# A change to a kernel

A Trainium2 kernel in raw Bass. Each change is traced through the code before it is run; then its result is given, and at the end why.

## The inputs

The reference program's inputs, by name, type and shape:

~~~text
x: float32 [6250, 256]
src: int32 [106250]
dst: int32 [106250]
L0_gnn_W1: float32 [256, 256]
L0_gnn_b1: float32 [256]
L0_gnn_W2: float32 [256, 256]
L0_gnn_b2: float32 [256]
L0_mix_Wq: float32 [256, 256]
L0_mix_Wkv: float32 [512, 256]
L0_mix_Wproj: float32 [256, 256]
L0_mix_bproj: float32 [256]
L0_ffn_router_w: float32 [32, 256]
L0_ffn_router_b: float32 [32]
L0_ffn_W1: float32 [32, 256, 64]
L0_ffn_b1: float32 [32, 64]
L0_ffn_W2: float32 [32, 64, 256]
L0_ffn_b2: float32 [32, 256]
~~~

## The kernel

This version passes the check below. Parts that the changes do not touch are left out, as marked.

~~~python
from contextlib import ExitStack
import concourse.bass as bass
from concourse import mybir
ALU = mybir.AluOpType
ACT = mybir.ActivationFunctionType
F32 = mybir.dt.float32
I32 = mybir.dt.int32
U32 = mybir.dt.uint32
N, D = 6250, 256
NB, NS = 125, 50
E = 106250
GC = 15
NG = 56
GE = 128 * GC
EC = NG * GC
NI = NS // 2
NW = NI * GC
QP = NG // 2
# ... lines 19 to 30 stand in the diff
    if isinstance(value, int) and value <= 0:
        return
    eng.wait_ge(sem, value)
def run(eng, n, stages, peel=4):
    lag = max(l for l, _ in stages)
    half = (n - peel) // 2
    def static(step):
        for l, work in stages:
            if 0 <= step - l < n:
                work(step - l, (step - l) % 2)
    for step in range(peel):
        static(step)
    with eng.Fori(0, half) as i:
        for u in range(2):
            for l, work in stages:
# ... lines 46 to 53 stand in the diff
        def sem(name):
            return ctx.enter_context(nc.semaphore(name))
        ps = ctx.enter_context(nc.psum_tensor("ps", [128, 8, 512], F32))
        x_sb = sb("x_sb", [NB, NS, D])
# ... lines 58 to 63 stand in the diff
        phase = ExitStack()
        def pb(name, shape, dt=F32):
            return phase.enter_context(nc.sbuf_tensor(name, shape, dt))[:]
        src_i = pb("src_i", [128, EC], I32)
        dst_i = pb("dst_i", [128, EC], I32)
        sf, df, tf = pb("sf", [128, EC]), pb("df", [128, EC]), pb("tf", [128, EC])
        bi = pb("bi", [128, EC], I32)
# ... lines 71 to 82 stand in the diff
        pre = [pb(f"pre{k}", [128, NW], BF16) for k in range(2)]
        prod = [pb(f"prod{k}", [128, NW]) for k in range(2)]
        vals = [pb(f"vals{k}", [128, GC, 2, NI], BF16) for k in range(2)]
# ... lines 86 to 90 left out
        agg_sb = pb("agg_sb", [NB, NS, D + 1])
# ... lines 92 to 97 left out
        bias = pb("bias", [128, D])
# ... lines 99 to 133 left out
        agg2 = pb("agg2", [NB, NS, D + 1])
        src2 = pb("src2", [128, EC], I32)
        dst2 = pb("dst2", [128, EC], I32)
        srcf = pb("srcf", [128, EC])
        nodes = pb("nodes", [128, PASS, NB])
        ixb = pb("ixb", [128, 2, UN // 2], U32)
        grow = pb("grow", [128, UN, D + 1])
        oneh = pb("oneh", [128, 2, PASS * NB])
# ... lines 142 to 168 stand in the diff
        p_b, pe_tr, a_xt, a_xt2, pe_kv, pe_yz = sem("p_b"), sem("pe_tr"), sem("a_xt"), sem("a_xt2"), sem("pe_kv"), sem("pe_yz")
        v_km, a_kx, v_kf, a_v, a_y, v_base, pe_cx = (sem(n) for n in ("v_km", "a_kx", "v_kf", "a_v", "a_y", "v_base", "pe_cx"))
        y_out, v_cx, v_bd, pe_ct, v_ct, pe_m, v_m = (sem(n) for n in ("y_out", "v_cx", "v_bd", "pe_ct", "v_ct", "pe_m", "v_m"))
        pe_q, v_qm, a_qx, v_qf, pe_dn, v_dn, v_rc, v_qs, pe_at, v_at = (sem(n) for n in (
            "pe_q", "v_qm", "a_qx", "v_qf", "pe_dn", "v_dn", "v_rc", "v_qs", "pe_at", "v_at"))
# ... lines 174 to 184 stand in the diff
            "r_oh", "r_pre", "pe_rk", "r_prod", "r_r", "r_ohr", "p_val", "pe_rt", "a_rv", "r_ready"))
        w_ix, a_hi, v_lo, v_o, pe_a, a_cn, pe_d, v_cm, v_cr, v_ev, x1_ready = (sem(n) for n in (
            "w_ix", "a_hi", "v_lo", "v_o", "pe_a", "a_cn", "pe_d", "w_cm", "w_cr", "v_ev", "x1_ready"))
        p_one, b_rc, b_x1, q_c = sem("p_one"), sem("b_rc"), sem("b_x1"), sem("q_c")
        w_in = [sem(f"w_in{k}") for k in range(4)]
# ... lines 190 to 195 stand in the diff
            last = E - (NG - 1) * GE
            rows = last // GC
            for t, w in ((t_src, src), (t_dst, dst)):
                eng.dma_start(t[:, 0:(NG - 1) * GC].rearrange("p (g c) -> p g c", c=GC),
                              w[0:(NG - 1) * GE].rearrange("(g p c) -> p g c", p=128, c=GC)).then_inc(done, 16)
                eng.dma_start(t[0:rows, (NG - 1) * GC:EC],
                              w[(NG - 1) * GE:(NG - 1) * GE + rows * GC].rearrange("(p c) -> p c", c=GC)).then_inc(done, 16)
                eng.dma_start(t[rows:rows + 1, (NG - 1) * GC:(NG - 1) * GC + last - rows * GC],
# ... lines 204 to 213 stand in the diff
                sp.dma_start(t[:], w.rearrange("(c p) o -> p c o", p=128)).then_inc(s_w, 16)
            sp.dma_start(bias_sb[:], bias3.rearrange("a d -> () a d").to_broadcast([128, 3, D])).then_inc(s_w, 16)
            for k in range(5):
                sp.wait_ge(a_y, 10 * (k + 1))
# ... lines 218 to 231 stand in the diff
                    sp.dma_start(o_v[a:b, 10 * k:10 * k + 10], x_sb[a:b, 10 * k:10 * k + 10]).then_inc(f_out, 16)
            sp.wait_ge(f_out, 160)
        @block.gpsimd
# ... lines 235 to 240 stand in the diff
            gp.memset(ones_f[:], 1.0).then_inc(q_c, 1)
            gp.memset(restart[:], 1.0).then_inc(q_c, 1)
            gp.memset(mhalf[:], -0.5).then_inc(q_c, 1)
            gp.wait_ge(q_c, 6)
            for m in (ident, ident_b):
                gp.affine_select(out=m[:], in_=m[:], compare_op=ALU.not_equal, fill=1.0, base=0,
                                 pattern=[[-1, 128]], channel_multiplier=1).then_inc(q_c, 1)
            gp.affine_select(out=before[:], in_=before[:], compare_op=ALU.is_gt, fill=0.0, base=0,
                             pattern=[[1, 128]], channel_multiplier=-1).then_inc(q_c, 1)
            gp.memset(restart[:].rearrange("p (i c) -> p i c", c=GC)[:, :, 0:1], 0.0).then_inc(q_c, 1)
            for t, pattern, base, mult in ((iota_b, [[1, 256]], 1, 0), (iota_r, [[1, 128]], 0, 0),
                                           (iota_i, [[1, NI]], 0, 0), (pcol, [[1, 1]], 0, 1)):
                gp.iota(t[:], pattern, base=base, channel_multiplier=mult, allow_small_or_imprecise_dtypes=True).then_inc(q_c, 1)
            def values(g, par):
                gp.wait_ge(r_oh, g + 1)
                wait(gp, pe_rt, g - 1)
                hot = ohI[par][:].rearrange("p (i c) -> p c i", c=GC)
                for k, t in enumerate((vd, vs)):
# ... lines 259 to 264 stand in the diff
            gp.memset(vv[:], 1.0).then_inc(s_id, 1)
            gp.wait_ge(s_id, 2)
            gp.affine_select(out=hm0[:].rearrange("p (a b) -> p a b", b=DH), in_=hm0[:].rearrange("p (a b) -> p a b", b=DH),
                             compare_op=ALU.is_ge, fill=0.0, base=0,
                             pattern=[[-DH, 128 // DH], [0, DH]], channel_multiplier=1).then_inc(s_id, 1)
            gp.wait_ge(s_id, 3)
            gp.affine_select(out=hmask[:].rearrange("p (a b) -> p a b", b=DH), in_=hm0[:].rearrange("p (a b) -> p a b", b=DH),
                             compare_op=ALU.is_ge, fill=0.0, base=DH - 1,
                             pattern=[[DH, 128 // DH], [0, DH]], channel_multiplier=-1).then_inc(s_id, 1)
            def add_bias(s, par):
                gp.wait_ge(v_ag, s + 1)
                gp.sem_inc(alone_gp, 1)
                gp.tensor_scalar(ve[:, par:par + 1], mv[:, par, 1:2], EPS, None, ALU.add).then_inc(p_ve, 1)
                gp.wait_ge(p_ve, s + 1)
                gp.tensor_tensor(rs[:, par:par + 1], ve[:, par:par + 1], mhalf[0:NB], ALU.pow).then_inc(v_rs, 1)
                gp.wait_ge(v_xn, s + 1)
                gp.tensor_tensor(x_sb[:, s, :], x_sb[:, s, :], bias[0:NB], ALU.add).then_inc(p_b, 1)
            gp.wait_ge(v_bias, 2)
            run(gp, NS, [(0, add_bias)])
            gp.wait_ge(y_out, 160)
            gp.wait_ge(v_at, G)
# ... lines 286 to 301 stand in the diff
                gp.memset(grow[:], 1.0).then_inc(s_c, 1)
                gp.iota(nodes[:], [[1, PASS], [NS, NB]], base=0, channel_multiplier=0,
                        allow_small_or_imprecise_dtypes=True).then_inc(s_c, 1)
# ... lines 305 to 307 left out
                def gather(it, j, first):
                    for hf in range(2):
                        if not first:
                            for k in range(UN // 2):
                                gp.wait_ge(g_in[hf * UN // 2 + k], it * 16)
                        gp.tensor_copy(ixb[:, hf, :], dst2[:, bass.ds(j * UN + hf * (UN // 2), UN // 2)]).then_inc(p_ix, 1)
                        gp.wait_ge(p_ix, it * 2 + hf + 1)
                        for k in range(UN // 2):
                            kk = hf * (UN // 2) + k
                            if not first:
                                gp.wait_ge(pe_e, it * UN - (UN - kk - 1))
                            gp.sem_inc(alone_gp, 1)
                            gp.indirect_dma_start(grow[:, kk, 0:D], None, y_table,
                                                  bass.IndirectOffsetOnAxis(ap=ixb[:, hf, k:k + 1], axis=0)
                                                  ).then_inc(g_in[kk], 16)
                STEPS = EC // UN
                gather(0, 0, True)
                with gp.Fori(1, STEPS) as j:
                    gather(j, j, False)
                with gp.Fori(1, NS // PASS) as r:
# ... lines 328 to 346 stand in the diff
                act.wait_ge(pe_rt, g + 1)
                act.copy(routed[:, :, :, bass.ds(g, 1)].rearrange("p k i a -> p k (i a)"),
                         ps[:, 2 + par, 0:2 * NI].rearrange("p (k i) -> p k i", k=2)).then_inc(a_rv, 1)
            run(act, NG, [(0, store_slots)])
            act.wait_ge(r_fit, 1)
            act.wait_ge(s_id, 4)
            def xt_copy(s, par):
                act.wait_ge(pe_tr, s + 1)
                wait(act, pe_yz, s - 1)
                act.copy(xt[:, par], ps[:, par, 0:250].rearrange("p (c n) -> p c n", c=2)).then_inc(a_xt, 1)
                act.copy(xnT[:, :, bass.ds(s * NB, NB)], ps[:, par, 0:250].rearrange("p (c n) -> p c n", c=2)).then_inc(a_xt2, 1)
            def kv_act(s, par):
                act.wait_ge(pe_kv, s + 1)
                wait(act, pe_cx, s - 1)
# ... lines 361 to 363 left out
                act.copy(agg_sb[:, s, 0:D], ps[0:NB, 4 + par, 0:D]).then_inc(a_y, 1)
                act.wait_ge(v_km, s + 1)
                wait(act, v_kf, s - 1)
# ... lines 367 to 373 left out
            def high(q):
                for t in range(2):
                    k = (2 * q + t) % 4 if isinstance(q, int) else t
                    act.wait_ge(w_in[k], 16 * ((2 * q + t) // 4 + 1))
                    act.copy(y_hi[:, 2 * q + t, 0:D], raw[:, k, :]).then_inc(a_hi, 1)
            def counts(n, par):
                act.wait_ge(pe_a, n + 1)
                wait(act, pe_d, n - 1)
                act.copy(cnt_T[par][:].rearrange("p t h n -> p (t h n)"), ps[:, par, :]).then_inc(a_cn, 1)
            act.wait_ge(v_at, G)
            fast = act.value_load(fits[0:1, 0:1], min_val=0, max_val=1)
            with act.If(fast == 1):
# ... lines 386 to 389 left out
                for q in range(QP - 2, QP):
                    counts(q, q % 2)
# ... lines 392 to 411 stand in the diff
            pe.wait_ge(r_v, 1)
            pe.matmul(ps[:, 4, 0:NG], ones_f[0:1, :], df[0:1, :].rearrange("p (g c) -> p g c", c=GC)[:, :, 0:1].rearrange("p g a -> p (g a)"),
                      start=True, stop=True).then_inc(pe_base, 1)
            def ranks(g, par):
                pe.wait_ge(r_pre, g + 1)
                wait(pe, r_prod, g - 1)
                total = pre[par][:].rearrange("p (i c) -> p i c", c=GC)[:, :, GC - 1:GC].to_broadcast([128, NI, GC])
                pe.matmul(ps[:, par, 0:NW], before[:], total, start=True, stop=False)
                pe.matmul(ps[:, par, 0:NW], ident_b[:], pre[par][:], start=False, stop=True).then_inc(pe_rk, 1)
            def route(g, par):
                pe.wait_ge(r_ohr, g + 1)
                pe.wait_ge(p_val, g * 2 + 2)
                wait(pe, a_rv, g - 1)
                for c in range(GC):
                    mm = pe.matmul(ps[:, 2 + par, 0:2 * NI], ohr[par][:, c, :], vals[par][:, c].rearrange("p k i -> p (k i)"),
                                   start=(c == 0), stop=(c == GC - 1))
                mm.then_inc(pe_rt, 1)
# ... lines 429 to 435 left out
            def tr(s, par):
                pe.wait_ge(v_xn, s + 1)
                wait(pe, a_xt2, s - 1)
                for c in range(2):
                    mm = pe.transpose(ps[:, par, c * NB:(c + 1) * NB], xn[:, par, c * 128:(c + 1) * 128], ident[0:NB, 0:NB])
                mm.then_inc(pe_tr, 1)
            def kvyz(s, par):
# ... lines 443 to 445 left out
                for c in range(2):
                    mm = pe.matmul(ps[0:NB, 2 + par, :], xt[:, par, c, :], wkv_sb[:, c, :], start=(c == 0), stop=(c == 1))
# ... lines 448 to 450 left out
                for c in range(2):
                    mm = pe.matmul(ps[0:NB, 4 + par, :], xt[:, par, c, :], wyz_sb[:, c, :], start=(c == 0), stop=(c == 1))
                mm.then_inc(pe_yz, 1)
            def context(s, par):
                pe.wait_ge(v_kf, s + 1)
                pe.wait_ge(a_v, s + 1)
                for c in range(2):
                    mm = pe.matmul(ps[:, 6 + c, 0:129], kf[:, par, c * 128:(c + 1) * 128], vv[:, par, c * 129:(c + 1) * 129],
# ... lines 459 to 464 left out
            for c in range(2):
                mm = pe.transpose(ps[:, 0, c * 128:(c + 1) * 128], cbd[:, c, :], ident[:])
            mm.then_inc(pe_ct, 1)
            pe.wait_ge(v_ct, 1)
            for c in range(2):
                mm = pe.matmul(ps[:, 1, c * 256:(c + 1) * 256], cbdT[:, c, :], wp_sb[:, c, :], start=True, stop=True)
            mm.then_inc(pe_m, 1)
            def q(g, par):
# ... lines 473 to 476 left out
                for o in range(2):
                    for c in range(2):
                        mm = pe.matmul(ps[:, 2 + par, o * 250:(o + 1) * 250], wq_sb[:, c, o * 128:(o + 1) * 128],
                                       xnT[:, c, bass.ds(g * 250, 250)], start=(c == 0), stop=(c == 1))
                mm.then_inc(pe_q, 1)
            def den(g, par):
                pe.wait_ge(v_qf, g + 1)
                wait(pe, v_dn, g - 1)
                for o in range(2):
                    mm = pe.matmul(ps[:, 4 + par, o * 250:(o + 1) * 250], ksb[:, o, :], qf[par][:, o * 250:(o + 1) * 250],
                                   start=True, stop=True)
                mm.then_inc(pe_dn, 1)
            def att(g, par):
                pe.wait_ge(v_qs, g + 1)
                wait(pe, v_at, g - 1)
                for t in range(2):
                    for o in range(2):
                        mm = pe.matmul(ps[0:NB, 6 + par, t * 256:(t + 1) * 256],
# ... lines 495 to 499 left out
            def count(n, buf, par):
                pe.wait_ge(v_o, n + 1)
                wait(pe, a_cn, n - 1)
                for t in range(2):
                    mm = pe.matmul(ps[:, par, t * 256:(t + 1) * 256], oht[:, buf, t, :], ohs[:, buf, t, :], start=True, stop=True)
                mm.then_inc(pe_a, 1)
            def add_up(n, q, par, first, last):
                pe.wait_ge(a_cn, n + 1)
                for t in range(2):
                    g = q * 2 + t
                    for h in range(2):
                        w = cnt_T[par][:, t, h, 0:NB + 1]
                        pe.matmul(ps[0:NB + 1, 2 + h, 0:D + 2], w, y_hi[:, g, :], start=(first and t == 0), stop=False)
                        mm = pe.matmul(ps[0:NB + 1, 2 + h, 0:D], w, y_lo[:, g, :], start=False, stop=(last and t == 1))
                mm.then_inc(pe_d, 1)
            def block_sums(i, n0, windows):
# ... lines 516 to 527 left out
                with pe.Fori(1, QP // 4) as m:
                    for u in range(4):
                        count(n0 + m * 4 + u, u, u % 2)
                        if windows:
                            pe.wait_ge(v_lo, m * 8 + u * 2)
# ... lines 533 to 540 left out
            def edges(it, first, last):
                for k in range(UN):
                    pe.wait_ge(g_in[k], it * 16 + 16)
                    pe.wait_ge(v_oh, it * UN + k + 1)
                    for c in range(PASS):
                        mm = pe.matmul(ps[0:NB, c, 0:D + 1], oneh[:, k % 2, c * NB:(c + 1) * NB], grow[:, k, :],
                                       start=(first and k == 0), stop=(last and k == UN - 1), skip_group_check=True)
                    mm.then_inc(pe_e, 1)
# ... lines 549 to 595 stand in the diff
            def then(ins):
                steps[0] += 1
                ins.then_inc(r_v, 1)
                v.wait_ge(r_v, steps[0])
            v.wait_ge(r_ld, 96)
            then(v.tensor_copy(df[:], dst_i[:]))
            then(v.tensor_copy(sf[:], src_i[:]))
            then(v.tensor_scalar(tf[:], sf[:], -(NS - 1) / 2, 1.0 / NS, ALU.add, ALU.mult))
            then(v.tensor_copy(bi[:], tf[:]))
# ... lines 605 to 712 left out
            def base(g, par):
# ... lines 714 to 732 left out
            def means(i):
# ... lines 734 to 738 left out
                for h in range(2):
                    last = v.scalar_tensor_tensor(x_sb[:, i * 2 + h, :], ps[0:NB, 2 + h, 0:D], cr[:, h:h + 1], x_sb[:, i * 2 + h, :],
# ... lines 741 to 756 left out
            with v.If(fast == 0):
# ... lines 758 to 760 left out
                STEPS = EC // UN
                def hot(it, j):
                    for k in range(UN):
# ... lines 764 to 773 stand in the diff
                    v.wait_ge(pe_e, r * STEPS * UN + STEPS * UN)
# ... lines 775 to 780 stand in the diff
                v.reciprocal(rc[:], rc0[:]).then_inc(b_rc, 1)
                v.wait_ge(b_rc, 2)
                with v.Fori(0, NS) as t:
# ... lines 784 to 823 stand in the diff
    import concourse.bacc as bacc
    from concourse.bass_utils import run_bass_kernel_spmd as launch
    a = {k: np.asarray(v) for k, v in inputs.items()}
    lay = {
        "x": a["x"], "src": a["src"], "dst": a["dst"],
        "wkv": a["L0_mix_Wkv"].T, "wyz": np.concatenate([a["L0_gnn_W2"].T, a["L0_gnn_W1"].T], 1),
# ... lines 830 to 837 stand in the diff
    for name, v in lay.items():
        v = np.ascontiguousarray(v)
        arrays[f"in_{name}"] = v
        args.append(nc.dram_tensor(f"in_{name}", v.shape, mybir.dt.from_np(v.dtype), kind="ExternalInput").ap())
    args.append(nc.dram_tensor("out_0", _OUT[0], F32, kind="ExternalOutput").ap())
# ... lines 843 to 845 left out
~~~

## The check

Each version is built for the chip and then run in the instruction-level simulator with its race detector on. The run must end, and the outputs must be finite and agree with the reference within bounds. A version can fail by a data race, a semaphore race, a deadlock, NaN or inf, wrong values, a read of memory that it has not written, or a refusal by the build. The simulator fills memory that was never written with NaN and refuses most reads of bytes that still belong to an earlier tile. The race detector takes semaphore waits and drains, with what follows from them, as order. Queue order serves between TensorE's matmuls and transposes, except in the row-tile case below; on another engine it does not order a compute instruction's write after an earlier compute instruction's read, whatever the distance. It also counts as data races, when nothing orders them, two engines on one PSUM bank and 32-partition quadrant, reads included; two matmuls from different row tiles of one tiling mode into one bank and quadrant; and two Pool instructions in which different Q7 cores both read or both write the same 16 partitions, the cores being counted from each operand's start partition. A wait on an engine's compute instruction covers its earlier compute instructions. Most reads of SBUF or PSUM bytes last written under another tensor's name are refused, padding included.

## Change 1, to the kernel above

~~~diff
--- before.py
+++ after.py
@@ -19,12 +19,13 @@
 RING = 4
 HEADS, DH = 8, 32
 NE, H = 32, 64
-JH = NE * H // 128
+TT = 82
+CH = TT // 2
+RG = 10
 G = NS // 2
 PASS = 5
 UN = 8
 EPS = 1e-5
-BIG = 1e30
 BF16 = mybir.dt.bfloat16
 F32R = mybir.dt.float32r
 def wait(eng, sem, value):
@@ -46,8 +47,25 @@
                 work(i * 2 + (peel + u - l), (peel + u - l) % 2)
     for step in range(peel + 2 * half, n + lag):
         static(step)
+def run4(eng, n, stages, peel=8):
+    lag = max(l for l, _ in stages)
+    turns = (n - peel) // 4
+    def static(step):
+        for l, work in stages:
+            if 0 <= step - l < n:
+                work(step - l, (step - l) % 4, (step - l) // 4)
+    for step in range(peel):
+        static(step)
+    with eng.Fori(0, turns) as i:
+        for u in range(peel, peel + 4):
+            for l, work in stages:
+                work(i * 4 + (u - l), (u - l) % 4, i + (u - l) // 4)
+    for step in range(peel + 4 * turns, n + lag):
+        static(step)
 def gps_layer(nc, x, src, dst, wkv, wyz, wq, wproj, bias3, rw, rb, w1, b1, w2, b2, out):
     y_table = nc.dram_tensor("y_table", [N, D], F32).ap()
+    tokens_in = nc.dram_tensor("tokens_in", [TT * 128, D], F32).ap()
+    tokens_out = nc.dram_tensor("tokens_out", [TT * 128, D], F32).ap()
     with ExitStack() as ctx:
         def sb(name, shape, dt=F32):
             return ctx.enter_context(nc.sbuf_tensor(name, shape, dt))
@@ -58,6 +76,8 @@
         routed = sb("routed", [128, 2, NI, NG])
         ident = sb("ident", [128, 128])
         mhalf = sb("mhalf", [128, 1])
+        before = sb("before", [128, 128], BF16)
+        pcol = sb("pcol", [128, 1])
         iota_b = sb("iota_b", [128, 256], BF16)
         window_ix = sb("window_ix", [128, NG], U32)
         fits = sb("fits", [1, 1], I32)
@@ -71,12 +91,11 @@
         bf, tile_f, blk, vs, vd = (pb(n, [128, EC]) for n in ("bf", "tile_f", "blk", "vs", "vd"))
         valid = pb("valid", [128, EC])
         base_f = pb("base_f", [128, NG])
-        pcol = pb("pcol", [128, 1])
+        zeros = pb("zeros", [128, D])
         win_f = pb("win_f", [128, NG])
         iota_i = pb("iota_i", [128, NI])
         iota_r = pb("iota_r", [128, 128], BF16)
         restart = pb("restart", [128, NW], BF16)
-        before = pb("before", [128, 128], BF16)
         ident_b = pb("ident_b", [128, 128], BF16)
         ones_f = pb("ones_f", [128, 128])
         ohI = [pb(f"ohI{k}", [128, NW], BF16) for k in range(2)]
@@ -142,27 +161,44 @@
         rc = pb("rc", [NB, NS])
         rc0 = pb("rc0", [NB, NS])
         phase.close()
-        w1_sb = pb("w1_sb", [128, 2, NE * H])
-        w2_sb = pb("w2_sb", [128, JH, D])
-        hs = pb("hs", [128, JH, 250])
-        off0 = pb("off0", [NE, NE * H])
+        w1_sb = pb("w1_sb", [128, 2, NE, H])
+        w2_sb = pb("w2_sb", [H + 1, NE, D + 1])
+        b1_sb = pb("b1_sb", [H, NE])
         rw_sb = pb("rw_sb", [128, 2, NE])
         rb_sb = pb("rb_sb", [128, NE])
-        b1_sb = pb("b1_sb", [128, JH])
-        b2_sb = pb("b2_sb", [NE, D])
-        iota_e = pb("iota_e", [128, NE])
-        xfT = pb("xfT", [128, 2, 2, NB])
-        lg = pb("lg", [NB, 2, NE])
-        mx = pb("mx", [NB, 2, 8])
-        mi = pb("mi", [NB, 2, 8], U32)
-        mf = pb("mf", [NB, 2, 1])
-        oe = pb("oe", [NB, 2, NE])
-        oeT = pb("oeT", [NE, 2, NB])
         fst = pb("fst", [NB, 2, 6])
-        fmv = pb("fmv", [NB, 2, 2])
-        frs = pb("frs", [NB, 2])
+        fmv = pb("fmv", [NB, NS, 2])
+        frs = pb("frs", [NB, NS])
         fve = pb("fve", [NB, 2])
-        fxf = pb("fxf", [NB, 2, D])
+        fxf = pb("fxf", [NB, 2, 2, D])
+        xfT = pb("xfT", [128, 2, 2, 250])
+        lg = pb("lg", [NB, NS, NE])
+        hot_e = pb("hot_e", [NB, NS, NE])
+        best = pb("best", [NB, NS])
+        falling = pb("falling", [NB, NE])
+        oe = pb("oe", [NB, NE, NS])
+        oe2 = pb("oe2", [NB, NE, NS])
+        place = pb("place", [NB, NE, NS])
+        fresh = pb("fresh", [NB, NE, NS])
+        mine = pb("mine", [NB, NE], BF16)
+        ones_b = pb("ones_b", [128, 128], BF16)
+        tiles_f, tiles_to, tiles_from = (pb(n, [128, NE]) for n in ("tiles_f", "tiles_to", "tiles_from"))
+        tiles_i = pb("tiles_i", [128, NE], I32)
+        one_e = pb("one_e", [128, NE])
+        shift = pb("shift", [NB, NE])
+        below = pb("below", [128, NE])
+        expert_f = pb("expert_f", [128, 1])
+        tile_expert = pb("tile_expert", [1, 128], I32)
+        slot_f = pb("slot_f", [NB, NS])
+        slot_u = pb("slot_u", [NB, NS], U32)
+        slot_ix = pb("slot_ix", [NB, 2, RG // 2], U32)
+        rows = pb("rows", [NB, RG, D])
+        xs = pb("xs", [128, 4, 2, D])
+        xsT = pb("xsT", [128, 2, 2, 2, 128])
+        w1_x = pb("w1_x", [128, 4, 2, H])
+        w2_x = pb("w2_x", [H + 1, 4, D + 1])
+        hT = pb("hT", [H + 1, 2, 2, 128])
+        ys = pb("ys", [128, 4, 2, D])
         phase.close()
         s_in, s_w, s_id, s_c = sem("s_in"), sem("s_w"), sem("s_id"), sem("s_c")
         v_bias, v_st, v_ag, v_rs, v_xn = sem("v_bias"), sem("v_st"), sem("v_ag"), sem("v_rs"), sem("v_xn")
@@ -174,11 +210,17 @@
         s_e, v_e, p_ix, p_z, v_sub, v_oh, pe_e, pe_pass, v_agg = (sem(n) for n in (
             "s_e", "v_e", "p_ix", "p_z", "v_sub", "v_oh", "pe_e", "pe_pass", "v_agg"))
         g_in = [sem(f"g_in{k}") for k in range(UN)]
-        s_f, p_ve, p_k = sem("s_f"), sem("p_ve"), sem("p_k")
-        f_c, f_rc, f_x1, f_st, f_ag, f_rs, f_xf = (sem(n) for n in ("f_c", "f_rc", "f_x1", "f_st", "f_ag", "f_rs", "f_xf"))
-        f_tr, f_xt, f_lg, f_lb, f_mx, f_ix, f_if, f_oh, f_ot, f_os, f_h, f_hs, f_o, f_r, f_y = (sem(n) for n in (
-            "f_tr", "f_xt", "f_lg", "f_lb", "f_mx", "f_ix", "f_if", "f_oh", "f_ot", "f_os", "f_h", "f_hs", "f_o", "f_r", "f_y"))
-        f_out = sem("f_out")
+        p_ve, p_k = sem("p_ve"), sem("p_k")
+        s_rt, s_ew, f_st, f_ag, f_rs, f_xf, f_tr, f_xt, f_lg, f_lb = (sem(n) for n in (
+            "s_rt", "s_ew", "f_st", "f_ag", "f_rs", "f_xf", "f_tr", "f_xt", "f_lg", "f_lb"))
+        z_out, f_oe, f_oe2, f_cnt, pe_cnt, f_ecol, pe_ecol, f_te, f_slot = (sem(n) for n in (
+            "z_out", "f_oe", "f_oe2", "f_cnt", "pe_cnt", "f_ecol", "pe_ecol", "f_te", "f_slot"))
+        p_sx, f_row, pe_xs, a_xs, p_wx, pe_hid, v_hid, pe_ys, a_ys, f_y, f_out = (sem(n) for n in (
+            "p_sx", "f_row", "pe_xs", "a_xs", "p_wx", "pe_hid", "v_hid", "pe_ys", "a_ys", "f_y", "f_out"))
+        sc_out = [sem(f"sc_out{k}") for k in range(RG)]
+        re_in = [sem(f"re_in{k}") for k in range(RG)]
+        xs_in = [sem(f"xs_in{k}") for k in range(4)]
+        ys_out = [sem(f"ys_out{k}") for k in range(4)]
         alone_v, alone_gp = sem("alone_v"), sem("alone_gp")
         r_ld, r_pad, r_v, pe_base, r_fit, pe_fit = (sem(n) for n in ("r_ld", "r_pad", "r_v", "pe_base", "r_fit", "pe_fit"))
         r_oh, r_pre, pe_rk, r_prod, r_r, r_ohr, p_val, pe_rt, a_rv, r_ready = (sem(n) for n in (
@@ -190,6 +232,8 @@
         x_v = x.rearrange("(b s) d -> b s d", s=NS)
         y_v = y_table.rearrange("(b s) d -> b s d", s=NS)
         o_v = out.rearrange("(b s) d -> b s d", s=NS)
+        in_v = tokens_in.rearrange("(t p) d -> p t d", p=128)
+        out_v = tokens_out.rearrange("(t p) d -> p t d", p=128)
         HALVES = ((0, 112), (112, NB))
         block = ctx.enter_context(nc.Block())
         def load_edges(eng, t_src, t_dst, done):
@@ -204,10 +248,14 @@
                               w[(NG - 1) * GE + rows * GC:E].rearrange("(p c) -> p c", p=1)).then_inc(done, 16)
         @block.sync
         def _(sp):
-            sp.wait_ge(r_pad, 2)
+            sp.wait_ge(r_pad, 3)
             load_edges(sp, src_i, dst_i, r_ld)
             for a, b in HALVES:
                 sp.dma_start(x_sb[a:b], x_v[a:b]).then_inc(s_in, 16)
+            for k in range(2):
+                sp.dma_start(tokens_in.rearrange("(p t) d -> p (t d)", t=TT)[:, k * CH * D:(k + 1) * CH * D].rearrange("p (a d) -> p a d", d=D),
+                             zeros[:].rearrange("p (a d) -> p a d", a=1).to_broadcast([128, CH, D])).then_inc(z_out, 16)
+            sp.wait_ge(z_out, 32)
             sp.wait_ge(r_fit, 1)
             sp.wait_ge(a_rv, NG)
             for k, (t, w) in enumerate(((wkv_sb, wkv), (wyz_sb, wyz), (wq_sb, wq), (wp_sb, wproj))):
@@ -218,14 +266,22 @@
                 for a, b in HALVES:
                     sp.dma_start(y_v[a:b, 10 * k:10 * k + 10], agg_sb[a:b, 10 * k:10 * k + 10, 0:D]).then_inc(y_out, 16)
             sp.wait_ge(x1_ready, 1)
+            sp.dma_start(rw_sb[:], rw.rearrange("(c p) o -> p c o", p=128)).then_inc(s_rt, 16)
+            sp.dma_start(rb_sb[:], rb.rearrange("n -> () n").to_broadcast([128, NE])).then_inc(s_rt, 16)
             for c in range(2):
-                sp.dma_start(w1_sb[:, c].rearrange("p (e h) -> p e h", e=NE),
-                             w1[:, c * 128:(c + 1) * 128].rearrange("e p h -> p e h")).then_inc(s_f, 16)
-            sp.dma_start(w2_sb, w2.rearrange("(j p) d -> p j d", p=128)).then_inc(s_f, 16)
-            sp.dma_start(rw_sb[:], rw.rearrange("(c p) o -> p c o", p=128)).then_inc(s_f, 16)
-            sp.dma_start(rb_sb[:], rb.rearrange("n -> () n").to_broadcast([128, NE])).then_inc(s_f, 16)
-            sp.dma_start(b1_sb[:], b1).then_inc(s_f, 16)
-            sp.dma_start(b2_sb[:], b2).then_inc(s_f, 16)
+                sp.dma_start(w1_sb[:, c], w1[:, c * 128:(c + 1) * 128].rearrange("e p h -> p e h")).then_inc(s_ew, 16)
+            sp.dma_start(w2_sb[0:H, :, 0:D], w2.rearrange("e h d -> h e d")).then_inc(s_ew, 16)
+            sp.dma_start(w2_sb[H:H + 1, :, 0:D], b2.rearrange("e d -> () e d")).then_inc(s_ew, 16)
+            sp.dma_start(b1_sb[:], b1).then_inc(s_ew, 16)
+            def load(c, k, r):
+                wait(sp, pe_xs, c - 3)
+                sp.dma_start(xs[:, k], in_v[:, bass.ds(c * 2, 2)]).then_inc(xs_in[k], 16)
+            def store(c, k, r):
+                sp.wait_ge(a_ys, c + 1)
+                sp.dma_start(out_v[:, bass.ds(c * 2, 2)], ys[:, k]).then_inc(ys_out[k], 16)
+            for k in range(RG):
+                sp.wait_ge(sc_out[k], 16 * NS // RG)
+            run4(sp, CH, [(0, load), (3, store)])
             for k in range(5):
                 sp.wait_ge(f_y, 10 * (k + 1))
                 for a, b in HALVES:
@@ -235,6 +291,7 @@
         def _(gp):
             gp.memset(src_i[:], -1).then_inc(r_pad, 1)
             gp.memset(dst_i[:], 0).then_inc(r_pad, 1)
+            gp.memset(zeros[:], 0.0).then_inc(r_pad, 1)
             gp.memset(ident[:], 0.0).then_inc(q_c, 1)
             gp.memset(ident_b[:], 0.0).then_inc(q_c, 1)
             gp.memset(before[:], 1.0).then_inc(q_c, 1)
@@ -259,6 +316,7 @@
                     col = t[:, bass.ds(g * GC, GC)].rearrange("p (c a) -> p c a", a=1).to_broadcast([128, GC, NI])
                     gp.tensor_tensor(vals[par][:, :, k, :], hot, col, ALU.mult).then_inc(p_val, 1)
             run(gp, NG, [(0, values)])
+            gp.wait_ge(z_out, 32)
             gp.wait_ge(r_fit, 1)
             gp.wait_ge(a_rv, NG)
             gp.memset(hm0[:], 1.0).then_inc(s_id, 1)
@@ -286,16 +344,19 @@
             fast = gp.value_load(fits[0:1, 0:1], min_val=0, max_val=1)
             with gp.If(fast == 1):
                 gp.memset(y_hi[:, :, D:D + 2].bitcast(F32), 1.0).then_inc(p_one, 1)
-                with gp.Fori(0, NG // 4) as j:
+                def windows(j):
                     for k in range(4):
-                        gp.wait_ge(w_in[k], j * 16)
+                        wait(gp, w_in[k], j * 16)
                     gp.tensor_copy(wix[:, 0, :], window_ix[:, bass.ds(j * 4, 4)]).then_inc(w_ix, 1)
                     gp.wait_ge(w_ix, j + 1)
                     for k in range(4):
-                        gp.wait_ge(v_lo, j * 4)
+                        wait(gp, v_lo, j * 4)
                         gp.sem_inc(alone_gp, 1)
                         gp.indirect_dma_start(raw[:, k, :], None, y_table,
                                               bass.IndirectOffsetOnAxis(ap=wix[:, 0, k:k + 1], axis=0)).then_inc(w_in[k], 16)
+                windows(0)
+                with gp.Fori(1, NG // 4) as j:
+                    windows(j)
             with gp.If(fast == 0):
                 gp.memset(src2[:], -1).then_inc(s_c, 1)
                 gp.memset(dst2[:], 0).then_inc(s_c, 1)
@@ -328,19 +389,68 @@
                     with gp.Fori(0, STEPS) as j:
                         gather(r * STEPS + j, j, False)
             gp.wait_ge(x1_ready, 1)
-            gp.memset(off0[:], 0.0).then_inc(p_k, 1)
-            gp.iota(iota_e[:], [[1, NE]], base=0, channel_multiplier=0, allow_small_or_imprecise_dtypes=True).then_inc(p_k, 1)
-            gp.wait_ge(p_k, 2)
-            gp.affine_select(out=off0[:].rearrange("p (a b) -> p a b", b=H), in_=off0[:].rearrange("p (a b) -> p a b", b=H),
-                             compare_op=ALU.is_equal, fill=-BIG, base=0,
-                             pattern=[[-1, NE], [0, H]], channel_multiplier=1).then_inc(p_k, 1)
-            with gp.Fori(0, G) as g:
+            gp.memset(w2_sb[H:H + 1, :, D:D + 1], 1.0).then_inc(p_k, 1)
+            gp.memset(hT[H:H + 1], 1.0).then_inc(p_k, 1)
+            gp.memset(one_e[:], 1.0).then_inc(p_k, 1)
+            gp.memset(ones_b[:], 1.0).then_inc(p_k, 1)
+            gp.memset(fresh[:], 1.0).then_inc(p_k, 1)
+            gp.iota(falling[:], [[-1, NE]], base=NE, channel_multiplier=0, allow_small_or_imprecise_dtypes=True).then_inc(p_k, 1)
+            gp.wait_ge(p_k, 6)
+            gp.memset(fresh[:, :, 0:1], 0.0).then_inc(p_k, 1)
+            gp.wait_ge(s_ew, 80)
+            gp.tensor_copy(w2_sb[0:H, :, D:D + 1].rearrange("p e a -> p (e a)"), b1_sb[:]).then_inc(p_k, 1)
+            def root(g, par):
                 for t in range(2):
                     gp.wait_ge(f_ag, g * 2 + t + 1)
                     gp.sem_inc(alone_gp, 1)
-                    gp.tensor_scalar(fve[:, t:t + 1], fmv[:, t, 1:2], EPS, None, ALU.add).then_inc(p_ve, 1)
+                    gp.tensor_scalar(fve[:, t:t + 1], fmv[:, bass.ds(g * 2 + t, 1), 1:2].rearrange("p a b -> p (a b)"), EPS, None, ALU.add).then_inc(p_ve, 1)
                     gp.wait_ge(p_ve, g * 2 + t + 1 + NS)
-                    gp.tensor_tensor(frs[:, t:t + 1], fve[:, t:t + 1], mhalf[0:NB], ALU.pow).then_inc(f_rs, 1)
+                    gp.tensor_tensor(frs[:, bass.ds(g * 2 + t, 1)], fve[:, t:t + 1], mhalf[0:NB], ALU.pow).then_inc(f_rs, 1)
+            run(gp, G, [(0, root)])
+            def indices(j, half, done, turn):
+                for k in range(RG // 2):
+                    wait(gp, done[half * (RG // 2) + k], j * 16)
+                gp.tensor_copy(slot_ix[:, half], slot_u[:, bass.ds(j * RG + half * (RG // 2), RG // 2)]).then_inc(p_sx, 1)
+                gp.wait_ge(p_sx, turn + j * 2 + half + 1)
+            def send(j):
+                for half in range(2):
+                    indices(j, half, sc_out, 0)
+                    for u in range(half * (RG // 2), (half + 1) * (RG // 2)):
+                        gp.wait_ge(f_row, j * RG + u + 1)
+                        gp.sem_inc(alone_gp, 1)
+                        gp.indirect_dma_start(tokens_in, bass.IndirectOffsetOnAxis(ap=slot_ix[:, half, u % (RG // 2):u % (RG // 2) + 1], axis=0),
+                                              rows[:, u, :], None).then_inc(sc_out[u], 16)
+            gp.wait_ge(z_out, 32)
+            gp.wait_ge(f_slot, 1)
+            send(0)
+            with gp.Fori(1, NS // RG) as j:
+                send(j)
+            def pick(c, par):
+                for t in range(2):
+                    k = (par % 2) * 2 + t
+                    e = gp.value_load(tile_expert[0:1, bass.ds(c * 2 + t, 1)], min_val=0, max_val=NE - 1)
+                    wait(gp, pe_ys, c - 1)
+                    gp.tensor_copy(w1_x[:, k], w1_sb[:, :, bass.ds(e, 1), :].rearrange("p c e h -> p c (e h)")).then_inc(p_wx, 1)
+                    gp.tensor_copy(w2_x[:, k], w2_sb[:, bass.ds(e, 1), :].rearrange("p e d -> p (e d)")).then_inc(p_wx, 1)
+            gp.wait_ge(p_k, 8)
+            gp.wait_ge(f_te, 1)
+            run(gp, CH, [(0, pick)])
+            def fetch(j):
+                for half in range(2):
+                    indices(j, half, re_in, NS // RG * 2)
+                    for u in range(half * (RG // 2), (half + 1) * (RG // 2)):
+                        wait(gp, f_y, j * RG + (u + 1 - RG))
+                        gp.sem_inc(alone_gp, 1)
+                        gp.indirect_dma_start(rows[:, u, :], None, tokens_out,
+                                              bass.IndirectOffsetOnAxis(ap=slot_ix[:, half, u % (RG // 2):u % (RG // 2) + 1], axis=0)
+                                              ).then_inc(re_in[u], 16)
+            for k in range(RG):
+                gp.wait_ge(sc_out[k], 16 * NS // RG)
+            for k in range(4):
+                gp.wait_ge(ys_out[k], 16 * ((CH + 3 - k) // 4))
+            fetch(0)
+            with gp.Fori(1, NS // RG) as j:
+                fetch(j)
         @block.scalar
         def _(act):
             def store_slots(g, par):
@@ -392,20 +502,22 @@
                 with act.Fori(QP // 4, NI * QP // 4) as m:
                     for u in range(4):
                         counts(m * 4 + u, u % 2)
-            act.wait_ge(s_f, 112)
-            def xf_copy(g, par):
+            def tokens(g, par):
                 act.wait_ge(f_tr, g + 1)
-                act.wait_ge(f_h, g * JH)
-                act.wait_ge(f_lg, g * 2)
-                act.copy(xfT[:].rearrange("p c t n -> p (c t n)"), ps[:, 0, 0:500]).then_inc(f_xt, 1)
-                act.wait_ge(f_ot, g + 1)
-                act.copy(oeT[:].rearrange("p t n -> p (t n)"), ps[0:NE, 1, 0:250]).then_inc(f_os, 1)
-                act.wait_ge(f_o, g * 2)
-                for j in range(JH):
-                    act.wait_ge(f_h, g * JH + j + 1)
-                    act.activation(hs[:, j, :], ps[:, 2 + j % 2, 0:250], ACT.Relu, bias=b1_sb[:, j:j + 1]).then_inc(f_hs, 1)
-            with act.Fori(0, G) as g:
-                xf_copy(g, 0)
+                wait(act, f_lg, g - 1)
+                act.copy(xfT[:, par].rearrange("p c n -> p (c n)"), ps[:, par, 0:500]).then_inc(f_xt, 1)
+            run(act, G, [(0, tokens)])
+            act.wait_ge(f_oe, 1)
+            act.copy(oe2[:], oe[:]).then_inc(f_oe2, 1)
+            def turned(c, k, r):
+                act.wait_ge(pe_xs, c + 1)
+                wait(act, pe_hid, c - 1)
+                act.copy(xsT[:, k % 2].rearrange("p t c n -> p (t c n)"), ps[:, k % 2, :]).then_inc(a_xs, 1)
+            def experts_out(c, k, r):
+                act.wait_ge(pe_ys, c + 1)
+                wait(act, ys_out[k], r * 16)
+                act.activation(ys[:, k].rearrange("p t d -> p (t d)"), ps[:, 4 + k % 2, :], ACT.Relu).then_inc(a_ys, 1)
+            run4(act, CH, [(0, turned), (2, experts_out)])
         @block.tensor
         def _(pe):
             pe.wait_ge(q_c, 14)
@@ -549,47 +661,65 @@
             STEPS = EC // UN
             with pe.If(fast == 0):
                 pe.wait_ge(s_c, 4)
-                with pe.Fori(0, NS // PASS) as r:
-                    pe.wait_ge(v_agg, r)
+                def one_pass(r):
+                    wait(pe, v_agg, r)
                     edges(r * STEPS, True, False)
                     with pe.Fori(1, STEPS - 1) as j:
                         edges(r * STEPS + j, False, False)
                     edges(r * STEPS + (STEPS - 1), False, True)
+                one_pass(0)
+                with pe.Fori(1, NS // PASS) as r:
+                    one_pass(r)
             pe.wait_ge(x1_ready, 1)
-            pe.wait_ge(p_k, 3)
-            pe.wait_ge(s_f, 112)
-            def ffn(g):
+            pe.wait_ge(s_rt, 32)
+            def turn(g, par):
                 pe.wait_ge(f_xf, g * 2 + 2)
+                wait(pe, f_xt, g - 1)
                 for c in range(2):
                     for t in range(2):
-                        mm = pe.transpose(ps[:, 0, c * 250 + t * NB:c * 250 + (t + 1) * NB], fxf[:, t, c * 128:(c + 1) * 128],
+                        mm = pe.transpose(ps[:, par, c * 250 + t * NB:c * 250 + (t + 1) * NB], fxf[:, par, t, c * 128:(c + 1) * 128],
                                           ident[0:NB, 0:NB])
                 mm.then_inc(f_tr, 1)
+            def logits(g, par):
                 pe.wait_ge(f_xt, g + 1)
+                wait(pe, f_lb, g - 1)
                 for t in range(2):
                     for c in range(2):
-                        mm = pe.matmul(ps[0:NB, 1, t * NE:(t + 1) * NE], xfT[:, c, t, :], rw_sb[:, c, :], start=(c == 0), stop=(c == 1))
-                    mm.then_inc(f_lg, 1)
-                pe.wait_ge(f_oh, g * 2 + 2)
-                for t in range(2):
-                    mm = pe.transpose(ps[0:NE, 1, t * NB:(t + 1) * NB], oe[:, t, :], ident[0:NB, 0:NB])
-                mm.then_inc(f_ot, 1)
-                pe.wait_ge(f_os, g + 1)
-                for j in range(JH):
-                    wait(pe, f_hs, g * JH + j - 1) if j else None
-                    for c in range(2):
-                        pe.matmul(ps[:, 2 + j % 2, 0:250], w1_sb[:, c, j * 128:(j + 1) * 128],
-                                  xfT[:, c].rearrange("p t n -> p (t n)"), start=(c == 0), stop=False)
-                    pe.matmul(ps[:, 2 + j % 2, 0:250], off0[:, j * 128:(j + 1) * 128], oeT[:].rearrange("p t n -> p (t n)"),
-                              start=False, stop=True).then_inc(f_h, 1)
-                pe.wait_ge(f_hs, g * JH + JH)
-                pe.wait_ge(f_r, g * 2)
-                for t in range(2):
-                    for j in range(JH):
-                        pe.matmul(ps[0:NB, 4 + t, 0:D], hs[:, j, t * NB:(t + 1) * NB], w2_sb[:, j, :], start=(j == 0), stop=False)
-                    pe.matmul(ps[0:NB, 4 + t, 0:D], oeT[:, t, :], b2_sb[:], start=False, stop=True).then_inc(f_o, 1)
-            with pe.Fori(0, G) as g:
-                ffn(g)
+                        mm = pe.matmul(ps[0:NB, 2 + par, t * NE:(t + 1) * NE], xfT[:, par, c, t * NB:(t + 1) * NB], rw_sb[:, c, :],
+                                       start=(c == 0), stop=(c == 1))
+                mm.then_inc(f_lg, 1)
+            run(pe, G, [(0, turn), (1, logits)])
+            pe.wait_ge(p_k, 6)
+            pe.wait_ge(f_cnt, 1)
+            pe.matmul(ps[0:NB, 4, 0:NE], before[0:NB, 0:NB], mine[:], start=True, stop=True)
+            pe.matmul(ps[:, 4, NE:2 * NE], ones_b[0:NB, :], mine[:], start=True, stop=True).then_inc(pe_cnt, 1)
+            pe.wait_ge(f_ecol, 1)
+            pe.matmul(ps[0:1, 5, 0:128], expert_f[:], ident[:], start=True, stop=True).then_inc(pe_ecol, 1)
+            def turn_sorted(c, k, r):
+                pe.wait_ge(xs_in[k], r * 16 + 16)
+                wait(pe, a_xs, c - 1)
+                for t in range(2):
+                    for h in range(2):
+                        mm = pe.transpose(ps[:, k % 2, (t * 2 + h) * 128:(t * 2 + h + 1) * 128], xs[:, k, t, h * 128:(h + 1) * 128], ident[:])
+                mm.then_inc(pe_xs, 1)
+            def hidden(c, k, r):
+                pe.wait_ge(a_xs, c + 1)
+                pe.wait_ge(p_wx, c * 4 + 4)
+                wait(pe, v_hid, (c - 1) * 2)
+                for t in range(2):
+                    for h in range(2):
+                        mm = pe.matmul(ps[0:H, 2 + k % 2, t * 128:(t + 1) * 128], w1_x[:, (k % 2) * 2 + t, h, :], xsT[:, k % 2, t, h, :],
+                                       start=(h == 0), stop=(h == 1))
+                mm.then_inc(pe_hid, 1)
+            def outputs(c, k, r):
+                pe.wait_ge(v_hid, c * 2 + 2)
+                wait(pe, a_ys, c - 1)
+                for t in range(2):
+                    mm = pe.matmul(ps[:, 4 + k % 2, t * D:(t + 1) * D], hT[:, k % 2, t, :], w2_x[:, (k % 2) * 2 + t, 0:D], start=True, stop=True)
+                mm.then_inc(pe_ys, 1)
+            pe.wait_ge(p_k, 8)
+            pe.wait_ge(f_te, 1)
+            run4(pe, CH, [(0, turn_sorted), (1, hidden), (2, outputs)])
         @block.vector
         def _(v):
             steps = [0]
@@ -764,10 +894,10 @@
                         v.wait_ge(pe_e, it * UN + k - 1)
                         v.tensor_scalar(oneh[:, k % 2], nodes[:].rearrange("p a b -> p (a b)"),
                                         srcf[:, bass.ds(j * UN + k, 1)], None, ALU.is_equal).then_inc(v_oh, 1)
-                with v.Fori(0, NS // PASS) as r:
+                def one_pass(r):
                     v.wait_ge(v_sub, r + 1)
                     for k in range(UN):
-                        v.wait_ge(pe_e, r * STEPS * UN + (k - 1 if k >= 2 else 0))
+                        wait(v, pe_e, r * STEPS * UN + (k - 1 if k >= 2 else 0))
                         v.tensor_scalar(oneh[:, k % 2], nodes[:].rearrange("p a b -> p (a b)"), srcf[:, k:k + 1], None, ALU.is_equal).then_inc(v_oh, 1)
                     with v.Fori(1, STEPS) as j:
                         hot(r * STEPS + j, j)
@@ -775,6 +905,9 @@
                     v.tensor_copy(agg2[:, bass.ds(r * PASS, PASS), :], ps[0:NB, 0:PASS, 0:D + 1]).then_inc(v_agg, 1)
                     v.wait_ge(v_oh, r * STEPS * UN + STEPS * UN)
                     v.tensor_scalar(srcf[:], srcf[:], -float(PASS), None, ALU.add).then_inc(v_sub, 1)
+                one_pass(0)
+                with v.Fori(1, NS // PASS) as r:
+                    one_pass(r)
                 v.wait_ge(v_agg, NS // PASS)
                 v.tensor_scalar(rc0[:], agg2[:, :, D], 1.0, None, ALU.max).then_inc(b_rc, 1)
                 v.wait_ge(b_rc, 1)
@@ -784,40 +917,80 @@
                     v.scalar_tensor_tensor(x_sb[:, t, :], agg2[:, t, 0:D], rc[:, bass.ds(t, 1)], x_sb[:, t, :], ALU.mult, ALU.add).then_inc(b_x1, 1)
                 v.wait_ge(b_x1, NS)
             v.sem_inc(x1_ready, 1)
-            v.wait_ge(s_f, 112)
-            v.wait_ge(p_k, 3)
-            with v.Fori(0, G) as g:
+            v.wait_ge(s_rt, 32)
+            v.wait_ge(p_k, 7)
+            def norm2(g, par):
                 for t in range(2):
                     s = g * 2 + t
                     v.bn_stats(fst[:, t], x_sb[:, s, :]).then_inc(f_st, 1)
                     v.wait_ge(f_st, s + 1)
                     v.sem_inc(alone_v, 1)
-                    v.bn_aggr(fmv[:, t], fst[:, t]).then_inc(f_ag, 1)
+                    v.bn_aggr(fmv[:, s, :], fst[:, t]).then_inc(f_ag, 1)
+                for t in range(2):
+                    s = g * 2 + t
                     v.wait_ge(f_ag, s + 1)
                     v.wait_ge(f_rs, s + 1)
-                    v.wait_ge(f_tr, g)
-                    v.tensor_scalar(fxf[:, t], x_sb[:, s, :], fmv[:, t, 0:1], frs[:, t:t + 1], ALU.subtract, ALU.mult).then_inc(f_xf, 1)
-                for t in range(2):
-                    s = g * 2 + t
-                    v.wait_ge(f_lg, g * 2 + 2)
-                    v.tensor_tensor(lg[:, t], ps[0:NB, 1, t * NE:(t + 1) * NE], rb_sb[0:NB], ALU.add).then_inc(f_lb, 1)
-                    v.wait_ge(f_lb, s + 1)
-                    v.sem_inc(alone_v, 1)
-                    v.max(mx[:, t], lg[:, t]).then_inc(f_mx, 1)
-                    v.wait_ge(f_mx, s + 1)
-                    v.sem_inc(alone_v, 1)
-                    v.max_index(mi[:, t], mx[:, t], lg[:, t]).then_inc(f_ix, 1)
-                    v.wait_ge(f_ix, s + 1)
-                    v.tensor_copy(mf[:, t], mi[:, t, 0:1]).then_inc(f_if, 1)
-                    v.wait_ge(f_if, s + 1)
-                    v.wait_ge(f_ot, g)
-                    v.tensor_scalar(oe[:, t], iota_e[0:NB], mf[:, t], None, ALU.is_equal).then_inc(f_oh, 1)
-                for t in range(2):
-                    s = g * 2 + t
-                    v.wait_ge(f_o, s + 1)
-                    v.scalar_tensor_tensor(x_sb[:, s, :], ps[0:NB, 4 + t, 0:D], 0.0, x_sb[:, s, :], ALU.max, ALU.add).then_inc(f_y, 1)
-                v.wait_ge(f_y, g * 2 + 2)
-                v.nop().then_inc(f_r, 2)
+                    wait(v, f_tr, g - 1)
+                    v.tensor_scalar(fxf[:, par, t], x_sb[:, s, :], fmv[:, s, 0:1], frs[:, bass.ds(s, 1)], ALU.subtract, ALU.mult).then_inc(f_xf, 1)
+            def logit_bias(g, par):
+                v.wait_ge(f_lg, g + 1)
+                v.tensor_tensor(lg[:, bass.ds(g * 2, 2), :], ps[0:NB, 2 + par, 0:2 * NE].rearrange("p (t e) -> p t e", e=NE),
+                                rb_sb[0:NB].rearrange("p (a e) -> p a e", a=1).to_broadcast([NB, 2, NE]), ALU.add).then_inc(f_lb, 1)
+            run(v, G, [(0, norm2), (1, logit_bias)])
+            v.wait_ge(f_lb, G)
+            over_e = [NB, NS, NE]
+            falling_e = falling.rearrange("p (a e) -> p a e", a=1).to_broadcast(over_e)
+            best_e = best.rearrange("p (s a) -> p s a", a=1).to_broadcast(over_e)
+            then(v.tensor_reduce(best, lg, mybir.AxisListType.X, ALU.max))
+            then(v.tensor_tensor(hot_e, lg, best_e, ALU.is_equal))
+            then(v.tensor_tensor(hot_e, hot_e, falling_e, ALU.mult))
+            then(v.tensor_reduce(best, hot_e, mybir.AxisListType.X, ALU.max))
+            v.tensor_tensor(oe, best.rearrange("p (a s) -> p a s", a=1).to_broadcast([NB, NE, NS]),
+                            falling.rearrange("p (e a) -> p e a", a=1).to_broadcast([NB, NE, NS]), ALU.is_equal).then_inc(f_oe, 1)
+            v.wait_ge(f_oe, 1)
+            then(v.tensor_reduce(slot_f[:, 0:NE], oe, mybir.AxisListType.X, ALU.add))
+            v.tensor_copy(mine, slot_f[:, 0:NE]).then_inc(f_cnt, 1)
+            v.wait_ge(pe_cnt, 1)
+            then(v.tensor_scalar(tiles_f, ps[:, 4, NE:2 * NE], 1.0 / 128, 127.0 / 256, ALU.mult, ALU.add))
+            then(v.tensor_copy(tiles_i, tiles_f))
+            then(v.tensor_copy(tiles_f, tiles_i))
+            then(v.tensor_tensor_scan(tiles_to, one_e, tiles_f, 0.0, ALU.mult, ALU.add))
+            then(v.tensor_tensor(tiles_from, tiles_to, tiles_f, ALU.subtract))
+            then(v.tensor_scalar(below, tiles_to, pcol[:, 0:1], None, ALU.is_le))
+            then(v.tensor_reduce(expert_f, below, mybir.AxisListType.X, ALU.add))
+            v.tensor_scalar(expert_f, expert_f, float(NE - 1), None, ALU.min).then_inc(f_ecol, 1)
+            then(v.scalar_tensor_tensor(shift, tiles_from[0:NB], 128.0, ps[0:NB, 4, 0:NE], ALU.mult, ALU.add))
+            v.wait_ge(f_oe2, 1)
+            then(v.scalar_tensor_tensor(oe2[:, :, 0:1], shift.rearrange("p (e a) -> p e a", a=1), -1.0, oe2[:, :, 0:1], ALU.add, ALU.add))
+            flat = "p e s -> p (e s)"
+            then(v.tensor_tensor_scan(place.rearrange(flat), fresh.rearrange(flat), oe2.rearrange(flat), 0.0, ALU.mult, ALU.add))
+            then(v.tensor_tensor(place, place, oe, ALU.mult))
+            then(v.tensor_reduce(slot_f, place.rearrange("p e s -> p s e"), mybir.AxisListType.X, ALU.add))
+            v.tensor_copy(slot_u, slot_f).then_inc(f_slot, 1)
+            v.wait_ge(pe_ecol, 1)
+            v.tensor_copy(tile_expert, ps[0:1, 5, 0:128]).then_inc(f_te, 1)
+            def norm_row(j):
+                for u in range(RG):
+                    s = j * RG + u
+                    wait(v, sc_out[u], j * 16)
+                    v.tensor_scalar(rows[:, u], x_sb[:, s, :], fmv[:, s, 0:1], frs[:, bass.ds(s, 1)], ALU.subtract, ALU.mult).then_inc(f_row, 1)
+            norm_row(0)
+            with v.Fori(1, NS // RG) as j:
+                norm_row(j)
+            def hidden_out(c, k):
+                v.wait_ge(pe_hid, c + 1)
+                wait(v, pe_ys, c - 1)
+                for t in range(2):
+                    v.tensor_scalar(hT[0:H, k % 2, t, :], ps[0:H, 2 + k % 2, t * 128:(t + 1) * 128], w2_x[0:H, (k % 2) * 2 + t, D:D + 1], 0.0,
+                                    ALU.add, ALU.max).then_inc(v_hid, 1)
+            run(v, CH, [(0, hidden_out)])
+            def add_rows(j):
+                for u in range(RG):
+                    v.wait_ge(re_in[u], j * 16 + 16)
+                    v.tensor_tensor(x_sb[:, j * RG + u, :], x_sb[:, j * RG + u, :], rows[:, u], ALU.add).then_inc(f_y, 1)
+            add_rows(0)
+            with v.Fori(1, NS // RG) as j:
+                add_rows(j)
 _OUT = ((N, D), "float32")
 def kernel(**inputs):
     import numpy as np
@@ -830,8 +1003,7 @@
         "wq": a["L0_mix_Wq"].T, "wproj": a["L0_mix_Wproj"].T,
         "bias3": np.stack([a["L0_gnn_b1"], a["L0_gnn_b2"], a["L0_mix_bproj"]]),
         "rw": a["L0_ffn_router_w"].T, "rb": a["L0_ffn_router_b"],
-        "w1": a["L0_ffn_W1"], "b1": a["L0_ffn_b1"].reshape(JH, 128).T,
-        "w2": a["L0_ffn_W2"].reshape(NE * H, D), "b2": a["L0_ffn_b2"],
+        "w1": a["L0_ffn_W1"], "b1": a["L0_ffn_b1"].T, "w2": a["L0_ffn_W2"], "b2": a["L0_ffn_b2"],
     }
     nc = bacc.Bacc("TRN2", target_bir_lowering=False, num_devices=1)
     arrays, args = {}, []
~~~

### Trace

1. The diff by hunk.
- Constants `TT=82`, `CH=41`, `RG=10`; `run4`, four slots; DRAM `tokens_in`, `tokens_out`.
- `before`, `pcol` become persistent; `zeros` joins phase 1; the last phase gets `w2_sb [65,32,257]`, `fmv`, `frs`, `oe`, `oe2`, `slot_*`, `rows`, `xs`, `xsT`, `w1_x`, `w2_x`, `hT`, `ys`, and new semaphores.
- SP: zero fill (`z_out`), weights (`s_rt`, `s_ew`), `load`/`store`.
- Pool: peeled `windows`, constants (`p_k`), `root`, `send`, `pick`, `fetch`.
- ACT: `tokens`, `oe2` copy, `turned`, `experts_out`.
- PE: peeled `one_pass`, `turn`/`logits` (banks 0-3), counts (banks 4, 5), three expert stages (banks 0-5).
- DVE: `norm2`, routing, `norm_row`, `hidden_out`, `add_rows`. Host: layouts of `b1`, `w2`.

2. Space of the last phase, bytes per partition: `w1_sb` 16384, `w2_sb` 32896, six tensors of 6400 (`lg`, `hot_e`, `oe`, `oe2`, `place`, `fresh`) 38400, `rows` 10240, `xs` and `ys` 16384, `fxf`, `xfT`, `xsT` about 12200, `w1_x`, `w2_x`, `hT` about 8200. That is about 135 KB; `x_sb` 51200 and `routed` 11200 bring it near 197 KB, against about 213 KB usable. Some persistent tensors are left out, so the margin is only approximate. Semaphores: about 29 net singles plus 28 in lists, against the 256 on the core, of which some are reserved.

3. Counts. `r_pad`: three memsets, wait 3. `s_rt`: two DMAs, 32. `s_ew`: five, 80. `p_k`: six, then `fresh` column 0 gives 7, the `b1` copy 8. `16 * NS // RG` is 80, five sends per `sc_out[u]`. `ys_out[k]`: chunks 0..40 give 11, 10, 10, 10 stores; `(44-k)//4` is 11, 10, 10, 10. All agree.

4. `zeros` is read by DMA and later overlaid. SP and Pool both wait on `z_out` 32 before writing the next phase, and ACT follows through `s_id` 4. The fill covers 128 x 82 rows, the whole of `tokens_in`, before the scatter, which waits on `z_out` again.

5. `norm2`, `root`, `turn`, `tokens`, `logits`. `fst[:, t]` is rewritten at g+1 after DVE waited `f_ag` s+1 in trip g. `fve[:, t]` is rewritten at s+2 after `f_ag` s+3; that `bn_aggr` follows the DVE wait on `f_rs` s+1, so the read of `fve` is done. `fxf[:, par]` at g=2 waits `f_tr` 1, transposes of g=0. Bank `par` at g=2 waits `f_xt` 1; `xfT` waits `f_lg` 1; bank 2+par waits `f_lb` 1. DVE order is norm2(1), logit_bias(0); PE order is turn(1), logits(0); each need is met without a cycle.

6. Count matmuls into bank 4: both have `start=True` on disjoint columns 0:32 and 32:64 and nothing accumulates, so cleared bits cost nothing. `mine` holds at most 50, exact in bf16. DVE reads bank 4 after `pe_cnt`. `outputs` writes bank 4 and 5 only after `pe.wait_ge(f_te, 1)`, which follows the read for `shift` and is the read of bank 5.

7. Tile counts: n/128 + 127/256. n=1 gives 0.5039, n=128 gives 1.496, n=129 gives 1.504, n=0 gives 0.496: a ceiling under round-to-nearest, the rounding that `tf`/`bi` with offset -24.5 also need. The sum of ceilings is at most 6250/128 + 32, below 82, so slots stay in bounds.

8. The short DVE sequence around `expert_f`. `v.tensor_scalar(expert_f, expert_f, ...)` follows a `then` wait. The next instruction writes `shift` and touches no `expert_f`. `tensor_copy(mine, slot_f[:, 0:NE])` reads `slot_f`; the later `tensor_reduce(slot_f, ...)` comes after `pe_cnt`, which follows `f_cnt`. `best` is read by the `oe` instruction and not written again. `oe2` is edited after `f_oe2`. Slot value: shift - 1 + running count, first token at `shift`. Closed.

9. `send` and `norm_row`. `rows[:, u]` at j=1 waits `sc_out[u]` 16. `slot_ix[:, half]` is rewritten after the five scatters of that half of j-1 complete. `slot_u` is written before `f_slot`. `p_sx` reaches 10, the `turn` offset of `fetch`. SP loads only after all ten reach 80.

10. Does `pick` overwrite weights still in use? Slots (c%2)*2+t wait `pe_ys` c-1, that is `outputs(c-2)`, which waited `v_hid` 2c-2, covering the DVE bias read of `w2_x` column D. `hidden(c)` waits `p_wx` 4c+4, and PE issues `outputs(c-2)` a step before `hidden(c)`. No cycle. The wait value is raised by separate increments of one engine only.

11. Who writes `w2_x` and `hT` before the first read? `w2_sb` rows 0:64 column D come from `b1_sb`, row 64 from the memset, columns 0:D from two DMAs; Pool waits `p_k` 8 after `s_ew` 80. `hT` row 64 is set to 1.0, rows 0:64 by DVE. `b1_sb` is `[64,32]`, matching `b1.T`. The `value_load` of `tile_expert` follows `f_te`; values are clipped to 31.

12. Pool cores. `memset(w2_sb[H:H+1, :, D:D+1])` and `memset(hT[H:H+1])` start at partition 64, so counted from the start partition, core 0 writes partitions 64-79. They are issued right after `gp.wait_ge(x1_ready, 1)` with no wait between. The next three, `memset(one_e[:])`, `memset(ones_b[:])` and `memset(fresh[:])`, start at partition 0 and span 128 or 125 partitions, so core 4 writes partitions 64-79. No wait separates them; the first is `p_k` 6, after all six. The check counts two Pool instructions in which different cores both write the same 16 partitions as a race, without a condition on bytes. The Trainium skill, page "GPSIMD Engine Reference", states that consecutive Pool instructions are no barrier between cores. Every Pool operand printed in the passing code starts at partition 0, so this pairing is new. It is reached on every schedule.

13. Remaining rings. `xs[:, k]` at c=4 waits `pe_xs` 1. Bank k%2 waits `a_xs` c-1; `xsT` waits `pe_hid` c-1; ACT order turned(c), experts_out(c-2) against PE turn(c), hidden(c-1), outputs(c-2) has no cycle. `ys[:, 0]` at c=4 waits `ys_out[0]` 16; SP issues store(0) at step 3, ahead of anything that needs chunk 4's output. `hidden_out` receives `par`, consistent with c%2. `run4` with n=41: 8 peeled, 8 turns, tail steps 40 to 43.

14. `fetch`: the first gathers follow `sc_out` 80 and all `ys_out`; at j=1, u=0 the wait is `f_y` 1, the add of row 0. Final stores wait `f_y` in tens. The peeled `windows` and `one_pass` drop only waits of value 0.

15. Weighing. Rings, counts and first writes close, and space appears to fit. A refusal of one of the many new operands cannot be excluded but no printed line shows one. The pair in step 12, the partition-64 memsets against `memset(one_e[:])`, is unordered on every run and comes before all expert work. The forecast is a data race between Pool cores at the start of the last phase.

Verdict before the run: it fails with a data race (chance of passing: 24 in 100).

### Result

The version failed with a data race.

~~~text
RaceCondition: Serialization hazard (Pool instruction with Q7 core 0 writing SBUF partitions 64-79 then Pool instruction with Q7 core 4 writing SBUF partitions 64-79): the earlier instruction is Pool instruction #361 and engine Pool is only synchronized with Pool instructions through #355 when the current instruction issues; two Q7 cores both reading, or both writing, the same 16 SBUF partitions at the same time can corrupt data and hang the Pool engine (seen on trn2 hardware). Make the Pool engine wait for the earlier instruction's completion before it issues the current one.
Earlier instruction:
I-721 :  PL Memset out=[dt.float32@hT_set+32768:[[512, 1], [1, 512]]] mode=Const constant=1065353216  update:S[p_k]++1
Current instruction:
I-722 :  PL Memset out=[dt.float32@one_e_set:[[32, 128], [1, 32]]] mode=Const constant=1065353216  update:S[p_k]++1
~~~

## Trying a fix

Step 12 already found this fault. I-721, Pool #361, is the memset of `hT` at partition H = 64, core 0 on partitions 64-79; I-722 is `gp.memset(one_e[:], 1.0)`, core 4 there. Pool is synchronized only through #355. A wait on `p_k` at 2 between them covers both partition-64 memsets.

~~~diff
--- before.py
+++ after.py
@@ -392,4 +392,5 @@
             gp.memset(w2_sb[H:H + 1, :, D:D + 1], 1.0).then_inc(p_k, 1)
             gp.memset(hT[H:H + 1], 1.0).then_inc(p_k, 1)
+            gp.wait_ge(p_k, 2)
             gp.memset(one_e[:], 1.0).then_inc(p_k, 1)
             gp.memset(ones_b[:], 1.0).then_inc(p_k, 1)
~~~

The two memsets at partition 64 share core 0, and the wait holds `one_e`, `ones_b`, `fresh` and the iota until both are complete. Both increments come before the wait, so it cannot deadlock, and the totals 6, 7 and 8 stay. The other new Pool compute operands start at partition 0. The run stopped before the routing, scatter and expert stages, so a second fault there is the main risk; the rings and counts traced there appear closed. Chance of passing: 72 in 100.

The patched version passed the check.

The run confirms that `gp.wait_ge(p_k, 2)` removes the reported pair and that no second fault follows under the check; the patched version was not run on a chip. It cures the fault: both memsets at partition 64 complete before `one_e` is written. It gives up only their overlap with the constants that follow, and keeps the whole change.

## Why change 1 failed

The deciding rule comes from the check and the message: different Q7 cores that both write the same 16 partitions unordered are a race, even in different tensors. Before change 1 the printed Pool instructions start at partition 0, so each partition kept one core. The message says that the overlap can corrupt data and hang Pool on trn2.

The trace in hindsight. Step 12 decided it and holds. Step 2's "about 29 net singles" is false: the change adds 30 single semaphores (10 + 9 + 11) and removes 24 (1 + 7 + 15 + 1), a net of 6. Step 13's "tail steps 40 to 43" fits SP alone, whose lag is 3; PE and ACT have lag 2 and stop at step 42. Step 2's space total lacked the persistent tensors other than `x_sb` and `routed`, and step 7 assumed round-to-nearest conversion. The patched version passed, so the build accepts the space and the operands, and the simulator's output values agree with the reference.

To carry over. When two Pool compute instructions both write, or both read, the same 16 partitions from different start partitions, different Q7 cores serve them. Look for a wait between them that covers the completion of the earlier one, even when the tensors differ.
